# A change to a kernel

A Trainium2 kernel in Tile for eight cores. Each change is traced through the code before it is run; then its result is given, and at the end why.

## The inputs

From the reference program:

~~~python
kernel_name = 'mk_seq_preln_d1_jaxref_r8_125019'
_drawn_inputs = setup_float32
def setup_float32(seed: int=0):
    np.random.seed(seed)
    _w = jnp.asarray
    def _L0_attn_setup():
        import jax, jax.numpy as jnp
        import numpy as np
        B, S, HID = (1, 256, 512)
        NH, NKV = (32, 8)
        HD = HID // NH
        GROUPS = NH // NKV
        ROPE_THETA = 10000.0
        def _rope_cos_sin(seq_len, head_dim, dtype=jnp.float32):
            inv_freq = 1.0 / ROPE_THETA ** (jnp.arange(0, head_dim, 2, dtype=jnp.float32) / head_dim)
            t = jnp.arange(seq_len, dtype=jnp.float32)
            freqs = jnp.outer(t, inv_freq)
            emb = jnp.concatenate([freqs, freqs], axis=-1)
            return (jnp.cos(emb).astype(dtype), jnp.sin(emb).astype(dtype))
        def _rotate_half(x):
            x1, x2 = jnp.split(x, 2, axis=-1)
            return jnp.concatenate([-x2, x1], axis=-1)
        def _apply_rope(x, cos, sin):
            return x * cos[None, None] + _rotate_half(x) * sin[None, None]
        key = jax.random.key(0)
        k1, k2, k3, k4, k5 = jax.random.split(key, 5)
        return {'hidden_states': jax.random.normal(k1, (B, S, HID), jnp.float32), 'Wq': jax.random.normal(k2, (NH * HD, HID), jnp.float32) * 0.02, 'Wk': jax.random.normal(k3, (NKV * HD, HID), jnp.float32) * 0.02, 'Wv': jax.random.normal(k4, (NKV * HD, HID), jnp.float32) * 0.02, 'Wo': jax.random.normal(k5, (HID, NH * HD), jnp.float32) * 0.02}
    _L0_attn_in = _L0_attn_setup()
    def _L0_ffn_setup():
        import jax, jax.numpy as jnp
        import numpy as np
        HIDDEN = 512
        INTER = 1376
        key = jax.random.key(0)
        k0, k1, k2, k3 = jax.random.split(key, 4)
        scale_h = 1.0 / np.sqrt(HIDDEN)
        scale_i = 1.0 / np.sqrt(INTER)
        return {'x': jax.random.normal(k0, (4, 32, HIDDEN), dtype=jnp.float32), 'w_gate': jax.random.normal(k1, (INTER, HIDDEN), dtype=jnp.float32) * scale_h, 'w_up': jax.random.normal(k2, (INTER, HIDDEN), dtype=jnp.float32) * scale_h, 'w_down': jax.random.normal(k3, (HIDDEN, INTER), dtype=jnp.float32) * scale_i}
    _L0_ffn_in = _L0_ffn_setup()
    _d = {'L0_attn_hidden_states': _L0_attn_in['hidden_states'], 'L0_attn_Wq': _L0_attn_in['Wq'], 'L0_attn_Wk': _L0_attn_in['Wk'], 'L0_attn_Wv': _L0_attn_in['Wv'], 'L0_attn_Wo': _L0_attn_in['Wo'], 'L0_ffn_w_gate': _L0_ffn_in['w_gate'], 'L0_ffn_w_up': _L0_ffn_in['w_up'], 'L0_ffn_w_down': _L0_ffn_in['w_down']}
    _x0 = _d['L0_attn_hidden_states']
    _d['L0_attn_hidden_states'] = jax.random.normal(jax.random.fold_in(jax.random.key(0), 1), (2, 1024, 512), dtype=_x0.dtype)
    del _x0
    return _d
def setup_float32(seed=0):
    import zlib
    import numpy as np
    out = dict(_drawn_inputs(seed))
    spreads = {}
    factors = {'L0_attn_Wq': 8.0, 'L0_attn_Wk': 8.0, 'L0_attn_Wv': 2.691, 'L0_attn_Wo': 2.788}
    for name, (base, spread) in spreads.items():
        noise = np.random.default_rng([zlib.crc32(name.encode()), seed]).standard_normal(out[name].shape)
        drawn = base * np.exp(spread * noise) if base else spread * noise
        out[name] = jnp.asarray(drawn.astype(out[name].dtype))
    for name, factor in factors.items():
        out[name] = (out[name] * factor).astype(out[name].dtype)
    return out
def setup_inputs():
    return {k: jnp.asarray(v).astype(jnp.bfloat16) for k, v in setup_float32(0).items()}
~~~

## The kernel

This version passes the check below. Lines that stand in the diff are not repeated here, as marked.

~~~python
# ... lines 1 to 3 stand in the diff
from concourse.libnrt import PhysicalAddress, get_dma_mask_from_physical, logical_to_physical_core_id
F32 = mybir.dt.float32
BF = mybir.dt.bfloat16
FP = mybir.dt.float16
I32 = mybir.dt.int32
AF = mybir.ActivationFunctionType
OP = mybir.AluOpType
AX = mybir.AxisListType
NEG = -1.0e9
GUESS = 28.0
GROUPS = [list(range(8))]
def input_shard_spec():
    return {"L0_attn_hidden_states": ("core_a", None, None)}
def _tables():
    inv = 1.0 / 10000.0 ** (np.arange(0, 16, 2, dtype=np.float32) / 16.0)
    t = np.arange(1024, dtype=np.float32)
    fr = np.outer(t, inv)
    cos = np.concatenate([np.cos(fr), np.cos(fr)], -1)
    sin = np.concatenate([-np.sin(fr), np.sin(fr)], -1)
    cs = np.stack([cos, sin], 1).astype(np.float16)
    kcs = np.ascontiguousarray(cs.reshape(8, 128, 2, 16).transpose(1, 2, 0, 3))
    qcs = np.ascontiguousarray(cs.reshape(2, 128, 4, 2, 16).transpose(2, 1, 3, 0, 4))
    v = np.arange(32)
    p = np.arange(128)
    L = np.zeros((4, 128, 128), np.float32)
    for i in range(4):
        m = (4 * v[:, None] + i < p[None]) & (p[None] <= 4 * v[:, None] + i + 4)
        L[i] = np.tile(np.where(m, NEG, 0.0), (4, 1))
    R = np.tile(np.where(v[:, None] >= v[None], 1.0, 0.0), (4, 1))
    tt = np.arange(128)
    kk = np.arange(512)
    M = np.stack([np.where(kk[None] <= 4 * tt[:, None] + i, 0.0, NEG) for i in range(4)])
    bf = ml_dtypes.bfloat16
    return kcs, qcs, L.astype(bf), R.astype(bf), M.astype(bf), np.eye(128, dtype=np.float32)
def kernel(tc, ins, outs):
    nc = tc.nc
    x = ins["L0_attn_hidden_states"]
    wq, wk, wv, wo = (ins["L0_attn_W" + s] for s in "qkvo")
    wg, wu, wd = ins["L0_ffn_w_gate"], ins["L0_ffn_w_up"], ins["L0_ffn_w_down"]
    out = outs[0]
    pid = nc.partition_id()
    own = pid % 4
    kcs_h, qcs_h, L_h, R_h, M_h, eye = _tables()
    dram = lambda a, n: nc.inline_tensor(a, name=n)
    kcs_d, qcs_d = dram(kcs_h, "kcs_d"), dram(qcs_h, "qcs_d")
# ... lines 49 to 59 stand in the diff
        woT = sb.tile([128, 4, 512], BF, name="woT")
        wgT = sb.tile([128, 4, 1376], BF, name="wgT")
        wuT = sb.tile([128, 4, 1376], BF, name="wuT")
        wdT = sb.tile([128, 11, 512], BF, name="wdT")
        xk = sb.tile([128, 8, 512], BF, name="xk")
        xo = sb.tile([128, 2, 512], BF, name="xo")
        kcs = sb.tile([128, 2, 8, 16], FP, name="kcs")
        qcs = sb.tile([128, 2, 2, 16], FP, name="qcs")
        Lm = sb.tile([128, 128], BF, name="Lm")
        Rm = sb.tile([128, 32], BF, name="Rm")
# ... lines 70 to 76 stand in the diff
        nc.sync.dma_start_transpose(wqT[:], wq[:, :])
        nc.sync.dma_start_transpose(xT[:, :, 512:1024], x0[512:1024, :])
        nc.sync.dma_start_transpose(woT[:], wo[:, :])
        nc.sync.dma_start_transpose(wgT[:], wg[:, :])
# ... lines 81 to 216 stand in the diff
                else:
                    nc.vector.tensor_reduce(mx[:, kb:kb + 1], S[:], AX.X, OP.max)
# ... lines 219 to 331 stand in the diff
            dv = out.rearrange("b (c t i) h -> c t b i h", c=2, i=4)[c]
            for arm in tc.SwitchCoreId([mybir.EngineType.Pool, mybir.EngineType.SP], n=128):
                base = arm.logical - arm.logical % 8
                me = arm.logical % 8
                phys = [logical_to_physical_core_id(base + r, 0, trn_type="TRN2") for r in range(8)]
                masks = [get_dma_mask_from_physical(phys[r], phys[0]) for r in range(8)]
                if me:
                    pa = PhysicalAddress.from_phys(phys[0])
                    cc.remote_dma(rc[c][:, me, :], yo[c][:], remote_sem=cc.sems[c], pid=pa.pnc, routing_id=pa.rid, dma_engine_mask=masks[me])
                else:
                    cc.wait_entry_barrier(synchronizes=[rc[c][:]])
                    nc.sync.dma_start(out=dv[:, 0, 0, :], in_=yo[c][:])
# ... lines 344 to 361 stand in the diff
~~~

## The check

Each version is built for the chip and then run in the instruction-level simulator with its race detector on. The run must end, and the outputs must be finite and agree with the reference within bounds. A version can fail by a data race, a semaphore race, a deadlock, NaN or inf, wrong values, a read of memory that it has not written, or a refusal by the build. The simulator fills memory that was never written with NaN and refuses most reads of bytes that still belong to an earlier tile. Tile gives a tile its slot at its first write; tiles of one tag take their slots in the order in which the code first writes them, while other ready work may be reordered; a deadlock over slots is found when the kernel is built.

## Change 1, to the kernel above

~~~diff
--- before.py
+++ after.py
@@ -1,3 +1,4 @@
+from contextlib import ExitStack
 import numpy as np
 import ml_dtypes
 from concourse import bass, mybir
@@ -49,11 +50,17 @@
     L_d, R_d, M_d = dram(L_h, "L_d"), dram(R_h, "R_d"), dram(M_h, "M_d")
     eyef_d = dram(eye.astype(np.float16), "eyef_d")
     eyeb_d = dram(eye.astype(ml_dtypes.bfloat16), "eyeb_d")
-    from contextlib import ExitStack
     with ExitStack() as es:
         sb = es.enter_context(tc.sbuf_pool(name="sb", bufs=1))
         wk_ = es.enter_context(tc.sbuf_pool(name="wk", bufs=2))
-        sp = es.enter_context(tc.psum_pool(name="sp", bufs=2))
+        pp = es.enter_context(tc.sbuf_pool(name="pp", bufs=4))
+        sps = es.enter_context(tc.psum_pool(name="sps", bufs=3))
+        spo = es.enter_context(tc.psum_pool(name="spo", bufs=1))
+        spm = es.enter_context(tc.psum_pool(name="spm", bufs=1))
+        def wide(dt=F32):
+            return sps.tile([128, 2, 512 if dt == F32 else 1024], dt, name="S", tag="S")
+        def bank(shape, dt=F32):
+            return spm.tile(shape, dt, name="mp", tag="misc")
         xT = sb.tile([128, 4, 1024], BF, name="xT")
         wkvT = sb.tile([128, 4, 256], BF, name="wkvT")
         wqT = sb.tile([128, 4, 512], BF, name="wqT")
@@ -70,7 +77,9 @@
         Mk = sb.tile([128, 512], BF, name="Mk")
         idf = sb.tile([128, 128], FP, name="idf")
         idb = sb.tile([128, 128], BF, name="idb")
+        onesb = sb.tile([128, 128], BF, name="onesb")
         x0 = x[0]
+        nc.vector.memset(onesb[:], 1.0 / 512.0)
         nc.sync.dma_start_transpose(wkvT[:, :, 0:128], wk[:, :])
         nc.sync.dma_start_transpose(wkvT[:, :, 128:256], wv[:, :])
         nc.sync.dma_start_transpose(xT[:, :, 0:512], x0[0:512, :])
@@ -81,136 +90,152 @@
         nc.sync.dma_start_transpose(wuT[:], wu[:, :])
         nc.sync.dma_start_transpose(wdT[:, 0:10, :], wd[:, 0:1280])
         nc.sync.dma_start_transpose(wdT[:, 10:11, :], wd[:, 1248:1376])
-        nc.vector.memset(wdT[0:32, 10, :], 0.0)
+        nc.gpsimd.memset(wdT[0:32, 10, :], 0.0)
         xr = x0.rearrange("(k p) h -> p k h", p=128)
         nc.scalar.dma_start(xk[:, 0:4, :], xr[:, 0:4, :])
         nc.scalar.dma_start(xo[:], x0.rearrange("(c t four) h -> t c (four h)", c=2, four=4)[:, :, bass.ds(own * 512, 512)])
         nc.scalar.dma_start(xk[:, 4:8, :], xr[:, 4:8, :])
+        nc.gpsimd.dma_start(idf[:], eyef_d[:])
         nc.gpsimd.dma_start(kcs[:], kcs_d[:])
         nc.gpsimd.dma_start(qcs[:], qcs_d.rearrange("i t a c d -> t i (a c d)")[:, bass.ds(own, 1), :])
-        nc.gpsimd.dma_start(idf[:], eyef_d[:])
+        nc.gpsimd.dma_start(Mk[:], M_d.rearrange("i t k -> t i k")[:, bass.ds(own, 1), :])
+        nc.gpsimd.dma_start(Lm[:], L_d.rearrange("i t k -> t i k")[:, bass.ds(own, 1), :])
+        nc.gpsimd.dma_start(Rm[:], R_d[:])
         nc.gpsimd.dma_start(idb[:], eyeb_d[:])
-        nc.gpsimd.dma_start(Lm[:], L_d.rearrange("i t k -> t i k")[:, bass.ds(own, 1), :])
-        nc.gpsimd.dma_start(Mk[:], M_d.rearrange("i t k -> t i k")[:, bass.ds(own, 1), :])
-        nc.gpsimd.dma_start(Rm[:], R_d[:])
-        onesb = sb.tile([128, 128], BF, name="onesb")
-        nc.vector.memset(onesb[:], 1.0 / 512.0)
-        def rstd_of(var, n, name):
-            v = sb.tile([128, n], F32, name=name + "_v")
-            y = sb.tile([128, n], F32, name=name + "_y")
-            a = sb.tile([128, n], F32, name=name + "_a")
-            nc.vector.tensor_scalar(v[:], var, 1e-5, None, OP.add)
-            nc.vector.tensor_scalar(y[:].bitcast(I32), v[:].bitcast(I32), 1, None, OP.arith_shift_right)
-            nc.vector.tensor_scalar(y[:].bitcast(I32), y[:].bitcast(I32), -1, 0x5F3759DF, OP.mult, OP.add)
-            for _ in range(3):
-                nc.vector.tensor_tensor(a[:], y[:], y[:], OP.mult)
-                nc.vector.tensor_tensor(a[:], a[:], v[:], OP.mult)
-                nc.vector.tensor_scalar(a[:], a[:], -0.5, 1.5, OP.mult, OP.add)
-                nc.vector.tensor_tensor(y[:], y[:], a[:], OP.mult)
-            return y
+        KT = [sb.tile([128, 2, 512], FP, name=f"KT{b}") for b in range(2)]
+        V = [sb.tile([128, 4, 8, 32], BF, name=f"V{b}") for b in range(2)]
+        ktok = [sb.tile([128, 4, 8, 32], FP, name=f"ktok{b}") for b in range(2)]
+        qtok = [sb.tile([128, 32, 32], FP, name=f"qtok{c}") for c in range(2)]
+        qsel = [sb.tile([128, 2, 4, 32], FP, name=f"qsel{c}") for c in range(2)]
+        for b in range(2):
+            nc.gpsimd.memset(qtok[b][:], 0.0)
+            nc.gpsimd.memset(qsel[b][:], 0.0)
+            nc.gpsimd.memset(ktok[b][:], 0.0)
+            nc.gpsimd.memset(ktok[b][:, :, :, 16:17], 32.0)
+            nc.gpsimd.memset(V[b][:], 0.0)
+            nc.gpsimd.memset(V[b][:, :, :, 16:17], 1.0)
         def stats(src, n, name):
             st = sb.tile([128, n, 6], F32, name=name + "_st")
             mv = sb.tile([128, n, 2], F32, name=name + "_mv")
+            rs = sb.tile([128, n], F32, name=name + "_rs")
             for k in range(n):
                 nc.vector.bn_stats(st[:, k, :], src(k))
                 nc.vector.bn_aggr(mv[:, k, :], st[:, k, :])
-            return mv
-        wkvC = sb.tile([128, 4, 256], FP, name="wkvC")
-        wqC = sb.tile([128, 4, 512], FP, name="wqC")
-        for wT, wC, n in ((wkvT, wkvC, 256), (wqT, wqC, 512)):
-            mp = sp.tile([128, 512], F32, name="mp", tag="misc")
+            nc.gpsimd.tensor_scalar(rs[:], mv[:, :, 1], 1e-5, -0.5, OP.add, OP.pow)
+            return mv, rs
+        def weights_centred():
+            wC = sb.tile([128, 4, 256], FP, name="wkvC")
+            mp = bank([128, 512])
             for c in range(4):
-                nc.tensor.matmul(mp[:, 0:n], onesb[:], wT[:, c, :], start=c == 0, stop=c == 3)
-            nc.vector.tensor_tensor(wC[:], wT[:], mp[:, 0:n].unsqueeze(1).to_broadcast([128, 4, n]), OP.subtract)
-        mvo = stats(lambda k: xo[:, k, :], 2, "mvo")
-        rso = rstd_of(mvo[:, :, 1], 2, "rso")
-        xoT = sb.tile([128, 4, 256], BF, name="xoT")
-        xTv = xT[:].rearrange("p c (t four) -> p c t four", four=4)
-        KT = [sb.tile([128, 1024], FP, name=f"KT{h}") for h in range(2)]
-        V = sb.tile([128, 8, 8, 32], BF, name="V")
-        nc.gpsimd.memset(V[:], 0.0)
-        nc.gpsimd.memset(V[:, :, :, 16:17], 1.0)
-        def rope(src, dst, cs, shape):
-            n = shape
-            t1 = wk_.tile([128, 512], FP, name="ro1")
-            t2 = wk_.tile([128, 512], FP, name="ro2")
-            return t1, t2
-        def kv_group(b):
+                nc.tensor.matmul(mp[:, 0:256], onesb[:], wkvT[:, c, :], start=c == 0, stop=c == 3)
+            nc.vector.tensor_tensor(wC[:], wkvT[:], mp[:, 0:256].unsqueeze(1).to_broadcast([128, 4, 256]), OP.subtract)
+            return wC
+        def kv_block(b, wC, busy):
             ks = slice(4 * b, 4 * b + 4)
-            mv = stats(lambda k: xk[:, 4 * b + k, :], 4, f"mvk{b}")
-            rs = rstd_of(mv[:, :, 1], 4, f"rsk{b}")
-            kraw = wk_.tile([128, 4, 8, 16], FP, name="kraw")
+            mv, rs = stats(lambda k: xk[:, 4 * b + k, :], 4, f"k{b}")
+            yield
+            kraw = sb.tile([128, 4, 8, 16], FP, name=f"kraw{b}")
+            t1 = sb.tile([128, 4, 8, 16], FP, name=f"kt1{b}")
+            t2 = sb.tile([128, 4, 8, 16], FP, name=f"kt2{b}")
+            def project(pv, ks):
+                for n, k in enumerate(ks):
+                    kt = 4 * b + k
+                    for c in range(4):
+                        nc.tensor.matmul(pv[:, n, :], xT[:, c, kt * 128:(kt + 1) * 128], wC[:, c, :],
+                                         start=c == 0 and n % 2 == 0, stop=c == 3, skip_group_check=True)
+            def evac(pv, ks):
+                a, e = ks[0], ks[-1] + 1
+                n = e - a
+                for nn, k in enumerate(ks if not busy else ()):
+                    nc.scalar.activation(kraw[:, k], pv[:, nn, 0:128].rearrange("p (g d) -> p g d", d=16), AF.Identity, scale=rs[:, k:k + 1])
+                    nc.scalar.activation(V[b][:, k, :, 0:16], pv[:, nn, 128:256].rearrange("p (g d) -> p g d", d=16), AF.Identity, scale=rs[:, k:k + 1])
+                if busy:
+                    rb = rs[:, a:e].unsqueeze(2).to_broadcast([128, n, 128])
+                    nc.vector.tensor_tensor(kraw[:, a:e].rearrange("p k g d -> p k (g d)"), pv[:, 0:n, 0:128], rb, OP.mult)
+                    rb = rs[:, a:e].unsqueeze(2).unsqueeze(3).to_broadcast([128, n, 8, 16])
+                    nc.vector.tensor_tensor(V[b][:, a:e, :, 0:16], pv[:, 0:n, 128:256].rearrange("p k (g d) -> p k g d", d=16), rb, OP.mult)
+            if busy:
+                for ks2 in ((0, 1), (2, 3)):
+                    mp = bank([128, 2, 256])
+                    project(mp, ks2)
+                    yield
+                    evac(mp, ks2)
+            else:
+                S = wide()
+                pv = S[:].rearrange("p a (b n) -> p (a b) n", n=256)
+                project(pv, (0, 1, 2, 3))
+                evac(pv, (0, 1, 2, 3))
+            nc.vector.tensor_tensor(t1[:], kraw[:], kcs[:, 0, ks, :].unsqueeze(2).to_broadcast([128, 4, 8, 16]), OP.mult)
+            for d, s in ((slice(0, 8), slice(8, 16)), (slice(8, 16), slice(0, 8))):
+                nc.vector.tensor_tensor(t2[:, :, :, d], kraw[:, :, :, s], kcs[:, 1, ks, d].unsqueeze(2).to_broadcast([128, 4, 8, 8]), OP.mult)
+            nc.vector.tensor_tensor(ktok[b][:, :, :, 0:16], t1[:], t2[:], OP.add)
+            yield
+            tp = bank([128, 2, 4, 128], FP)
+            for h in range(2):
+                for k in range(4):
+                    nc.tensor.transpose(tp[:, h, k, :], ktok[b][:, k, 4 * h:4 * h + 4, :], idf[:])
+            yield
+            nc.vector.tensor_copy(KT[b][:], tp[:].rearrange("p h k t -> p h (k t)"))
+            yield
+        wq5 = wqT[:].rearrange("p k (h g j d) -> p k h j g d", h=2, g=4, j=4)
+        def transpose4(src, dt, idt, name):
+            tp = bank([128, 4, 128], dt)
             for k in range(4):
-                kt = 4 * b + k
-                mp = sp.tile([128, 512], F32, name="mp", tag="misc")
-                for c in range(4):
-                    nc.tensor.matmul(mp[:, 0:256], xT[:, c, kt * 128:(kt + 1) * 128], wkvC[:, c, :], start=c == 0, stop=c == 3)
-                nc.scalar.activation(kraw[:, k, :, :], mp[:, 0:128].rearrange("p (g d) -> p g d", d=16), AF.Identity, scale=rs[:, k:k + 1])
-                nc.scalar.activation(V[:, kt, :, 0:16], mp[:, 128:256].rearrange("p (g d) -> p g d", d=16), AF.Identity, scale=rs[:, k:k + 1])
-            kt_ = wk_.tile([128, 4, 8, 32], FP, name="ktok")
-            nc.gpsimd.memset(kt_[:], 0.0)
-            nc.gpsimd.memset(kt_[:, :, :, 16:17], 32.0)
-            t1 = wk_.tile([128, 4, 8, 16], FP, name="ro1")
-            t2 = wk_.tile([128, 4, 8, 16], FP, name="ro2")
-            cosb = kcs[:, 0, ks, :].unsqueeze(2).to_broadcast([128, 4, 8, 16])
-            nc.vector.tensor_tensor(t1[:], kraw[:], cosb, OP.mult)
-            for hf in range(2):
-                d = slice(8 * hf, 8 * hf + 8)
-                s = slice(8 - 8 * hf, 16 - 8 * hf)
-                nc.vector.tensor_tensor(t2[:, :, :, d], kraw[:, :, :, s], kcs[:, 1, ks, d].unsqueeze(2).to_broadcast([128, 4, 8, 8]), OP.mult)
-            nc.vector.tensor_tensor(kt_[:, :, :, 0:16], t1[:], t2[:], OP.add)
+                nc.tensor.transpose(tp[:, k, :], src[:, k * 128:(k + 1) * 128], idt[:])
+            yield
+            t = wk_.tile([128, 4, 128], dt, name=name)
+            nc.vector.tensor_copy(t[:], tp[:])
+            return t
+        def q_raw(c, mvo, rso):
+            xn = wk_.tile([128, 512], FP, name="xn")
+            nc.vector.tensor_scalar(xn[:], xo[:, c, :], mvo[:, c, 0:1], rso[:, c:c + 1], OP.subtract, OP.mult)
+            xnT = yield from transpose4(xn, FP, idf, "xnT")
+            return xnT
+        def q_block(c, xnT):
+            mp = bank([128, 32, 16])
             for h in range(2):
-                tp = sp.tile([128, 4, 128], FP, name="tp", tag="misc")
                 for k in range(4):
-                    nc.tensor.transpose(tp[:, k, :], kt_[:, k, 4 * h:4 * h + 4, :], idf[:])
-                nc.vector.tensor_copy(KT[h][:, b * 512:(b + 1) * 512], tp[:].rearrange("p k t -> p (k t)"))
-        def q_tok(c):
-            mp = sp.tile([128, 512], F32, name="mp", tag="misc")
-            nc.scalar.copy(xoT[:, :, c * 128:(c + 1) * 128], xTv[:, :, c * 128:(c + 1) * 128, bass.ds(own, 1)].rearrange("p c t o -> p c (t o)"))
-            for k in range(4):
-                nc.tensor.matmul(mp[:], xoT[:, k, c * 128:(c + 1) * 128], wqC[:, k, :], start=k == 0, stop=k == 3)
+                    nc.tensor.matmul(mp[:, 16 * h:16 * h + 16, :].rearrange("p (j g) d -> p j g d", g=4), xnT[:, k, :], wq5[:, k, h],
+                                     start=k == 0 and h == 0, stop=k == 3, skip_group_check=True)
+            yield
             qraw = wk_.tile([128, 32, 16], FP, name="qraw")
-            mph = mp[:].rearrange("p (h d) -> p h d", d=16)
-            nc.scalar.activation(qraw[:], mph, AF.Identity, scale=rso[:, c:c + 1])
             sq = wk_.tile([128, 32, 16], F32, name="sq")
-            nc.scalar.activation(sq[:], mph, AF.Square, scale=rso[:, c:c + 1])
-            q = wk_.tile([128, 2, 4, 4, 32], FP, name="qtok")
-            nc.gpsimd.memset(q[:], 0.0)
+            nc.scalar.copy(qraw[:], mp[:])
+            nc.scalar.activation(sq[:], mp[:], AF.Square)
+            yield
+            q = qtok[c]
             t1 = wk_.tile([128, 32, 16], FP, name="qo1")
             t2 = wk_.tile([128, 32, 16], FP, name="qo2")
             nc.vector.tensor_tensor(t1[:], qraw[:], qcs[:, 0, c, :].unsqueeze(1).to_broadcast([128, 32, 16]), OP.mult)
-            for hf in range(2):
-                d = slice(8 * hf, 8 * hf + 8)
-                s = slice(8 - 8 * hf, 16 - 8 * hf)
+            for d, s in ((slice(0, 8), slice(8, 16)), (slice(8, 16), slice(0, 8))):
                 nc.vector.tensor_tensor(t2[:, :, d], qraw[:, :, s], qcs[:, 1, c, d].unsqueeze(1).to_broadcast([128, 32, 8]), OP.mult)
-            for h in range(2):
-                hs = slice(16 * h, 16 * h + 16)
-                nc.vector.tensor_tensor(
-                    q[:, h, :, :, 0:16].rearrange("p j g d -> p g j d"),
-                    t1[:, hs, :].rearrange("p (g j) d -> p g j d", j=4),
-                    t2[:, hs, :].rearrange("p (g j) d -> p g j d", j=4), OP.add)
-            return q, sq
-        def guess_max(c, q, sq):
+            nc.vector.tensor_tensor(q[:, :, 0:16], t1[:], t2[:], OP.add)
             n2 = wk_.tile([128, 32], F32, name="n2")
             top = wk_.tile([128, 1], F32, name="top")
-            sel = wk_.tile([128, 2, 4, 4], F32, name="sel")
-            qs = wk_.tile([128, 2, 4, 4, 32], FP, name="qs")
+            sel = wk_.tile([128, 32], F32, name="sel")
+            qs = wk_.tile([128, 2, 4, 64], FP, name="qs")
             nc.vector.tensor_reduce(n2[:], sq[:], AX.X, OP.add)
             nc.vector.tensor_reduce(top[:], n2[:], AX.X, OP.max)
-            nc.vector.tensor_scalar(sel[:], n2[:].rearrange("p (h g j) -> p h j g", h=2, j=4), top[:], None, OP.is_ge)
-            nc.vector.tensor_tensor(qs[:], q[:], sel[:].unsqueeze(4).to_broadcast([128, 2, 4, 4, 32]), OP.mult)
+            nc.vector.scalar_tensor_tensor(qs[:].rearrange("p h j (g d) -> p (h j g) d", d=16), n2[:].unsqueeze(2).to_broadcast([128, 32, 16]), top[:],
+                                           q[:, :, 0:16], OP.is_ge, OP.mult)
             nc.vector.tensor_tensor(qs[:, :, 0:2], qs[:, :, 0:2], qs[:, :, 2:4], OP.add)
-            nc.vector.tensor_tensor(qs[:, :, 0], qs[:, :, 0], qs[:, :, 1], OP.add)
-            tp = sp.tile([128, 2, 128], FP, name="tps", tag="misc")
+            nc.vector.tensor_tensor(qsel[c][:, :, :, 0:16], qs[:, :, 0].rearrange("p h (g d) -> p h g d", d=16),
+                                    qs[:, :, 1].rearrange("p h (g d) -> p h g d", d=16), OP.add)
+            nc.vector.tensor_scalar(sel[:], n2[:], top[:], None, OP.is_ge)
+            yield
+            tp = bank([128, 2, 128], FP)
             for h in range(2):
-                nc.tensor.transpose(tp[:, h, :], qs[:, h, 0, :, :], idf[:])
+                nc.tensor.transpose(tp[:, h, :], qsel[c][:, h], idf[:])
+            yield
             qsT = wk_.tile([128, 2, 128], FP, name="qsT")
             nc.vector.tensor_copy(qsT[:], tp[:])
+            yield
             mx = wk_.tile([128, 2], F32, name="smx")
             for kb in range(c + 1):
-                S = sp.tile([128, 512], F32, name="Ss", tag="misc")
+                S = bank([128, 512])
                 for h in range(2):
-                    nc.tensor.matmul(S[:], qsT[:, h, :], KT[h][:, kb * 512:(kb + 1) * 512], start=h == 0, stop=h == 1)
+                    nc.tensor.matmul(S[:], qsT[:, h, :], KT[kb][:, h, :], start=h == 0, stop=h == 1)
+                yield
                 if kb == c:
                     tr = wk_.tile([128, 512], BF, name="trash")
                     nc.vector.tensor_tensor_reduce(tr[:], S[:], Mk[:], 1.0, NEG * 4, OP.add, OP.max, mx[:, kb:kb + 1])
@@ -219,113 +244,119 @@
             if c == 1:
                 nc.vector.tensor_tensor(mx[:, 0:1], mx[:, 0:1], mx[:, 1:2], OP.max)
             nc.vector.tensor_scalar(mx[:, 0:1], mx[:, 0:1], -1.0 / 32.0, GUESS / 8.0, OP.mult, OP.add)
-            nc.vector.tensor_scalar(q[:, :, :, :, 16], sel[:], mx[:, 0:1], -GUESS / 8.0, OP.mult, OP.add)
-        def q_transpose(q):
-            QT = []
+            nc.vector.tensor_scalar(q[:, :, 16], sel[:], mx[:, 0:1], -GUESS / 8.0, OP.mult, OP.add)
+            yield
+            QT = wk_.tile([128, 2, 4, 128], FP, name="QT")
+            tp = bank([128, 2, 4, 128], FP)
             for h in range(2):
-                tp = sp.tile([128, 4, 128], FP, name="tp", tag="misc")
                 for j in range(4):
-                    nc.tensor.transpose(tp[:, j, :], q[:, h, j, :, :], idf[:])
-                t = wk_.tile([128, 4, 128], FP, name=f"QT{h}")
-                nc.vector.tensor_copy(t[:], tp[:])
-                QT.append(t)
+                    nc.tensor.transpose(tp[:, h, j, :], q[:, 16 * h + 4 * j:16 * h + 4 * j + 4, :], idf[:])
+            yield
+            for h in range(2):
+                nc.vector.tensor_copy(QT[:, h], tp[:, h])
             return QT
-        def true_max(c, q, QT):
-            mx = wk_.tile([128, 2, 4, 4, 2], F32, name="mx")
-            for h in range(2):
+        class Attention:
+            def __init__(self, c, QT):
+                self.c, self.QT = c, QT
+                self.A = wk_.tile([128, 32, 16], FP, name="A")
+                self.P = {}
+                self.rounds = [(h, kt) for h in range(2) for kt in range(4 * c + 4)]
+            def W(self, kt):
+                return 128 - max(0, 32 * (kt - 4 * self.c))
+            def scores(self, h, kt):
+                W, QT = self.W(kt), self.QT
+                diag = kt >= 4 * self.c
+                S2 = [wide() for _ in range(2)]
+                for m in range(2 if diag else 1):
+                    for gg in range(4):
+                        r = slice(32 * gg, 32 * gg + 32)
+                        Sv = S2[gg // 2][:, gg % 2, 0:4 * W].rearrange("p (j w) -> p j w", w=W)
+                        if m == 0:
+                            nc.tensor.matmul(Sv, KT[kt // 4][r, h, (kt % 4) * 128:(kt % 4 + 1) * 128], QT[r, h, :, 128 - W:128],
+                                             start=True, stop=not diag, tile_position=(32 * gg, 0), skip_group_check=True)
+                        else:
+                            nc.tensor.matmul(Sv[:, :, 0:32], Lm[r, :], Rm[r, :].unsqueeze(1).to_broadcast([32, 4, 32]),
+                                             start=False, stop=True, tile_position=(32 * gg, 0), skip_group_check=True)
+                P = pp.tile([128, 4, 512], BF, name="P")
+                self.P[h, kt] = P
+                for gp in range(2):
+                    nc.scalar.activation(P[:, 2 * gp:2 * gp + 2, 0:4 * W], S2[gp][:, :, 0:4 * W], AF.Exp, scale=0.25)
+            def values(self, h, kt):
+                W = self.W(kt)
+                if kt == 0:
+                    self.O = spo.tile([128, 4, 128], F32, name="O")
+                P = self.P.pop((h, kt))
+                last = kt == 4 * self.c + 3
                 for gg in range(4):
-                    for jj in range(2):
-                        for kb in range(c + 1):
-                            S = sp.tile([128, 2, 512], F32, name="S", tag="S")
-                            for u in range(2):
-                                nc.tensor.matmul(S[:, u, :], QT[h][32 * gg:32 * gg + 32, 2 * jj + u, :],
-                                                 KT[h][32 * gg:32 * gg + 32, kb * 512:(kb + 1) * 512],
-                                                 start=True, stop=True, tile_position=(32 * gg, 0))
-                            if kb == c:
-                                for u in range(2):
-                                    tr = wk_.tile([128, 512], BF, name="trash")
-                                    nc.vector.tensor_tensor_reduce(tr[:], S[:, u, :], Mk[:], 1.0, NEG * 4, OP.add, OP.max, mx[:, h, 2 * jj + u, gg, kb:kb + 1])
-                            else:
-                                nc.vector.tensor_reduce(mx[:, h, 2 * jj:2 * jj + 2, gg, kb], S[:], AX.X, OP.max)
-            if c == 1:
-                nc.vector.tensor_tensor(mx[:, :, :, :, 0], mx[:, :, :, :, 0], mx[:, :, :, :, 1], OP.max)
-            nc.vector.tensor_scalar(q[:, :, :, :, 16], mx[:, :, :, :, 0], -1.0 / 32.0, None, OP.mult)
-        def attention(c, QT):
-            A = wk_.tile([128, 32, 16], FP, name="A")
-            for h in range(2):
-                O = sp.tile([128, 4, 128], F32, name="O", tag="O")
-                nkt = 4 * c + 4
-                for kt in range(nkt):
-                    t0 = max(0, 32 * (kt - 4 * c))
-                    W = 128 - t0
-                    diag = kt >= 4 * c
-                    P = wk_.tile([128, 4, 4, 128], BF, name="P")
-                    for gp in range(2):
-                        S = sp.tile([128, 2, 512], F32, name="S", tag="S")
-                        for u in range(2):
-                            gg = 2 * gp + u
-                            r = slice(32 * gg, 32 * gg + 32)
-                            Sv = S[:, u, 0:4 * W].rearrange("p (j w) -> p j w", w=W)
-                            nc.tensor.matmul(Sv, KT[h][r, kt * 128:(kt + 1) * 128], QT[h][r, :, t0:128],
-                                             start=True, stop=not diag, tile_position=(32 * gg, 0), skip_group_check=True)
-                            if diag:
-                                nc.tensor.matmul(Sv[:, :, 0:32], Lm[r, :], Rm[r, :].unsqueeze(1).to_broadcast([32, 4, 32]),
-                                                 start=False, stop=True, tile_position=(32 * gg, 0), skip_group_check=True)
-                        Pv = P[:].rearrange("p g j w -> p g (j w)")[:, 2 * gp:2 * gp + 2, 0:4 * W]
-                        nc.scalar.activation(Pv, S[:, :, 0:4 * W], AF.Exp, scale=0.25)
-                    for gg in range(4):
-                        Pg = P[:].rearrange("p g j w -> p g (j w)")[:, gg, 0:4 * W].rearrange("p (j w) -> p j w", w=W)
-                        nc.tensor.matmul(O[32 * gg:32 * gg + 32, :, t0:128], V[:, kt, 4 * h + gg, :], Pg,
-                                         start=kt == 0, stop=kt == nkt - 1, tile_position=(0, 32 * gg), skip_group_check=True)
-                Os = wk_.tile([128, 4, 128], BF, name="Os")
-                nc.vector.tensor_copy(Os[:], O[:])
-                tp = sp.tile([128, 4, 4, 32], BF, name="tpo", tag="misc")
+                    nc.tensor.matmul(self.O[32 * gg:32 * gg + 32, :, 128 - W:128], V[kt // 4][:, kt % 4, 4 * h + gg, :],
+                                     P[:, gg, 0:4 * W].rearrange("p (j w) -> p j w", w=W),
+                                     start=kt == 0, stop=last, tile_position=(0, 32 * gg), skip_group_check=True)
+                if last:
+                    self.Os = wk_.tile([128, 4, 128], BF, name="Os")
+                    nc.vector.tensor_copy(self.Os[:], self.O[:])
+                    return self.normalise(h, self.Os)
+            def normalise(self, h, Os):
+                tp = bank([128, 4, 4, 32], BF)
                 for j in range(4):
                     nc.tensor.transpose(tp[:, j, :, :], Os[:, j, :], idb[:])
+                yield
                 rl = wk_.tile([128, 4, 4], F32, name="rl")
                 nc.vector.reciprocal(rl[:], tp[:, :, :, 16])
-                nc.vector.tensor_tensor(A[:, 16 * h:16 * h + 16, :].rearrange("p (g j) d -> p j g d", j=4),
+                nc.vector.tensor_tensor(self.A[:, 16 * h:16 * h + 16, :].rearrange("p (g j) d -> p j g d", j=4),
                                         tp[:, :, :, 0:16], rl[:].unsqueeze(3).to_broadcast([128, 4, 4, 16]), OP.mult)
-            return A
-        def transpose4(src, dt, idt, name):
-            tp = sp.tile([128, 4, 128], dt, name="tp4", tag="misc")
-            for k in range(4):
-                nc.tensor.transpose(tp[:, k, :], src[:, k * 128:(k + 1) * 128], idt[:])
-            t = wk_.tile([128, 4, 128], dt, name=name)
-            nc.vector.tensor_copy(t[:], tp[:])
-            return t
-        def rest(c, A, yall):
-            AT = transpose4(A[:].rearrange("p h d -> p (h d)"), FP, idf, "AT")
-            mp = sp.tile([128, 512], F32, name="mp", tag="misc")
+                yield
+        def rest(c, A, yo, tail):
+            AT = yield from transpose4(A[:].rearrange("p h d -> p (h d)"), FP, idf, "AT")
+            mp = bank([128, 512])
             for k in range(4):
                 nc.tensor.matmul(mp[:], AT[:, k, :], woT[:, k, :], start=k == 0, stop=k == 3)
+            yield
             y = wk_.tile([128, 512], F32, name="y")
             nc.vector.tensor_tensor(y[:], mp[:], xo[:, c, :], OP.add)
-            mv = stats(lambda k: y[:], 1, f"mvy{c}")
-            rs = rstd_of(mv[:, :, 1], 1, f"rsy{c}")
+            mv, rs = stats(lambda k: y[:], 1, f"y{c}")
             yn = wk_.tile([128, 512], FP, name="yn")
             nc.vector.tensor_scalar(yn[:], y[:], mv[:, 0, 0:1], rs[:, 0:1], OP.subtract, OP.mult)
-            ynT = transpose4(yn[:], FP, idf, "ynT")
+            yield
+            ynT = yield from transpose4(yn, FP, idf, "ynT")
+            yield
             hT = wk_.tile([128, 11, 128], BF, name="hT")
-            for t0 in (0, 4, 8):
-                n = min(4, 11 - t0)
-                gp = sp.tile([128, 4, 128], F32, name="gp", tag="misc")
-                up = sp.tile([128, 4, 128], F32, name="up", tag="misc")
+            step = 4 if tail else 2
+            def gate_up(t0):
+                n = min(step, 11 - t0)
+                if tail:
+                    S = wide()
+                    gp, up = (S[:, i, 0:n * 128].rearrange("p (m t) -> p m t", t=128) for i in range(2))
+                else:
+                    S = bank([128, 4, 128])
+                    gp, up = S[:, 0:n], S[:, 2:2 + n]
                 for w, ps in ((wgT, gp), (wuT, up)):
                     for m in range(n):
                         s = 1248 if t0 + m == 10 else (t0 + m) * 128
                         for k in range(4):
-                            nc.tensor.matmul(ps[:, m, :], w[:, k, s:s + 128], ynT[:, k, :], start=k == 0 and m == 0,
-                                             stop=k == 3 and m == n - 1, skip_group_check=True)
+                            nc.tensor.matmul(ps[:, m, :], w[:, k, s:s + 128], ynT[:, k, :],
+                                             start=k == 0 and m == 0 and (tail or w is wgT), stop=k == 3, skip_group_check=True)
+                return n, gp, up
+            def act(t0, n, gp, up):
                 th = wk_.tile([128, 4, 128], F32, name="th")
                 a = wk_.tile([128, 4, 128], F32, name="sga")
-                nc.scalar.activation(th[:, 0:n, :], gp[:, 0:n, :], AF.Tanh, scale=0.5)
-                nc.vector.scalar_tensor_tensor(a[:, 0:n, :], th[:, 0:n, :], 1.0, gp[:, 0:n, :], OP.add, OP.mult)
-                nc.vector.scalar_tensor_tensor(hT[:, t0:t0 + n, :], a[:, 0:n, :], 0.5, up[:, 0:n, :], OP.mult, OP.mult)
-            mp = sp.tile([128, 512], F32, name="mp", tag="misc")
+                nc.scalar.activation(th[:, 0:n, :], gp, AF.Tanh, scale=0.5)
+                nc.vector.scalar_tensor_tensor(a[:, 0:n, :], th[:, 0:n, :], 1.0, gp, OP.add, OP.mult)
+                nc.vector.scalar_tensor_tensor(hT[:, t0:t0 + n, :], a[:, 0:n, :], 0.5, up, OP.mult, OP.mult)
+            if tail:
+                parts = [(t0, gate_up(t0)) for t0 in range(0, 11, step)]
+                for t0, p in parts:
+                    act(t0, *p)
+            else:
+                for t0 in range(0, 11, step):
+                    p = gate_up(t0)
+                    yield
+                    act(t0, *p)
+                    yield
+            mp = bank([128, 512])
             for m in range(11):
                 nc.tensor.matmul(mp[:], hT[:, m, :], wdT[:, m, :], start=m == 0, stop=m == 10)
-            nc.vector.tensor_tensor(yall[c][:], mp[:], y[:], OP.add)
+            yield
+            nc.vector.tensor_tensor(yo[c][:], mp[:], y[:], OP.add)
         yo = [sb.tile([128, 512], BF, name=f"yo{c}") for c in range(2)]
         rc = [sb.tile([128, 8, 512], BF, name=f"rc{c}") for c in range(2)]
         def send(cc, c):
@@ -344,18 +375,76 @@
                     cc.wait_inc(cc.sems[c], sum(bin(masks[r]).count("1") for r in range(1, 8)), acquire=[rc[c][:]])
                     nc.sync.dma_start(out=dv[:, 0, 1:4, :], in_=rc[c][:, 1:4, :])
                     nc.sync.dma_start(out=dv[:, 1, :, :], in_=rc[c][:, 4:8, :])
-        def heads(c):
-            q, sq = q_tok(c)
-            guess_max(c, q, sq)
-            return q_transpose(q)
-        kv_group(0)
-        QT0 = heads(0)
-        A0 = attention(0, QT0)
-        kv_group(1)
-        QT1 = heads(1)
-        with tc.collective(replica_groups=GROUPS, shared_outs=[rc[0][:], rc[1][:]], sems=2) as cc:
-            A1 = attention(1, QT1)
-            rest(0, A0, yo)
-            send(cc, 0)
-            rest(1, A1, yo)
-            send(cc, 1)
+        def run(g):
+            while True:
+                try:
+                    next(g)
+                except StopIteration as e:
+                    return e.value
+        class Filler:
+            def __init__(self):
+                self.q, self.out = [], {}
+            def add(self, key, g):
+                self.q.append((key, g))
+            def step(self):
+                if self.q:
+                    key, g = self.q[0]
+                    try:
+                        next(g)
+                    except StopIteration as e:
+                        self.out[key] = e.value
+                        self.q.pop(0)
+                        return True
+                    return True
+                return False
+            def drain(self):
+                while self.step():
+                    pass
+        wC = weights_centred()
+        mvo, rso = stats(lambda k: xo[:, k, :], 2, "xo")
+        xnT0 = run(q_raw(0, mvo, rso))
+        run(kv_block(0, wC, False))
+        QT0 = run(q_block(0, xnT0))
+        fill = Filler()
+        ENG = {mybir.EngineType.PE, mybir.EngineType.Activation, mybir.EngineType.DVE}
+        def attend(att, fill, per):
+            lag = []
+            for h, kt in att.rounds:
+                att.scores(h, kt)
+                lag.append((h, kt))
+                if len(lag) > 2:
+                    g = att.values(*lag.pop(0))
+                    if g is not None:
+                        fill.q.insert(0, (None, g))
+                for _ in range(per):
+                    fill.step()
+            return lag
+        def finish_values(att, fill, lag):
+            for p in lag:
+                g = att.values(*p)
+                fill.step()
+            return g
+        def side1():
+            yield from kv_block(1, wC, True)
+            xnT1 = yield from q_raw(1, mvo, rso)
+            return (yield from q_block(1, xnT1))
+        with tc.manual_schedule(engines=ENG):
+            att0 = Attention(0, QT0)
+            fill.add("QT1", side1())
+            lag = attend(att0, fill, 3)
+            g0 = finish_values(att0, fill, lag)
+            fill.drain()
+            QT1 = fill.out["QT1"]
+            with tc.collective(replica_groups=GROUPS, shared_outs=[rc[0][:], rc[1][:]], sems=2) as cc:
+                att1 = Attention(1, QT1)
+                def side0():
+                    yield from g0
+                    yield from rest(0, att0.A, yo, False)
+                    send(cc, 0)
+                fill.add("r0", side0())
+                lag = attend(att1, fill, 2)
+                g1 = finish_values(att1, fill, lag)
+                fill.drain()
+                run(g1)
+                run(rest(1, att1.A, yo, True))
+                send(cc, 1)
~~~

### Trace

1. The diff, hunk by hunk.
   - The import moves to the top.
   - Pool `sp` is replaced by `sps` (3), `spo` (1), `spm` (1) and an SBUF pool `pp` (4). `wide()` takes tag "S" and `bank()` takes tag "misc".
   - `onesb` is set earlier. The constant loads are reordered and one memset moves to Pool.
   - `KT`, `V`, `ktok`, `qtok` and `qsel` become per-block tiles, all but `KT` with Pool memsets.
   - `rstd_of` becomes a Pool `pow`.
   - K/V, Q, guess and `rest` become generators; attention becomes the class `Attention`, in which only `normalise` is one.
   - The tail becomes `Filler`, `attend`, `finish_values`, and a `manual_schedule` over PE, Activation and DVE.

2. PSUM space. A wide tile is 2 x 512 x 4 = 4096 bytes, two banks, and three slots give six. `O` is 4 x 128 x 4 = 2048 bytes, one bank. The misc tiles are at most 2048 bytes (`[128, 2, 4, 128]` FP is 1024 x 2), one bank. The sum is eight banks, exactly the 16 KiB per partition. It fits, but "misc" has a single slot.

3. Accumulation flags. In `project`, n = 0 starts and n = 1 does not, with both in one bank. The start of n = 0 clears the bank's bits, so the first matmul of n = 1 overwrites. The Trainium skill's PSUM page allows this first idiom for disjoint columns. In the wide view, n = 2 opens the second bank with its own start. `q_block` (h = 0 only) and the untailed `gate_up` (`tail or w is wgT`) follow the same rule. No stale sum arises.

4. Row tiles. In `scores`, gg = 0..3 go to `S2[gg // 2][:, gg % 2]`, which is four separate banks. The mask matmul of each gg returns to its own bank. Within a round no two row tiles share a bank. In `values`, the four gg go to four quadrants of `O`, and kt = 0 has W = 128 for both c, so all columns are started.

5. Head order. `wq5[:, k, h]` is (j g d), so the token layout is 16h + 4j + g. `q[:, 16h+4j : +4]` transposes to rows 32g + d. `KT` rows come from `ktok[:, k, 4h:4h+4]`, also 32g + d. `sel` and `n2` share q's order. `qs` folds j = 2,3 into 0,1 and then writes `qsel` columns 0:16, with the rest zeroed by a memset. Normalisation of `xn` replaces weight centring for Q. Values agree.

6. Operands. `pow` on Pool reads `mv` and writes `rs`, both in SBUF, so the PSUM rule is not touched. The Trainium skill does not say whether the op is accepted there. The busy `evac` takes one PSUM input and one SBUF broadcast. `scalar_tensor_tensor` in `act` has one PSUM input each time.

7. Wide slots. Each round writes two wide tiles and its two exps are emitted before the next round, so a third and fourth tile wait only on earlier emitted reads. The tail's three parts fill exactly three slots before `act` begins. `O` for h = 1 is first written after the `Os` copy. `P` has at most three tiles outstanding against four slots.

8. The misc slot under interleaving. `fill.q.insert(0, (None, g))` puts `normalise` before a generator that may be suspended. Can that happen while the suspended generator has a written misc tile whose readers are not yet emitted? The suspension points must be counted.

9. First attention, per = 3. `side1` yields as follows:
   - 1 after stats (closed).
   - 2 and 3 after projections (open).
   - 4 after rope (closed).
   - 5 after transposes (open).
   - 6 after the copy (closed).
   - 7 in `transpose4` (open).
   - 8 after the Q matmul (open).
   - 9 and 10 (closed).
   - 11 (open).
   - 12 (closed).
   - 13 and 14 after S (open).
   - 15 after `q[:, :, 16]` (closed).
   - 16 (open), then return.

   Round i pops round i - 2. The last h = 0 round is index 3, popped at round 5, after 5 x 3 = 15 steps. The state is yield 15, closed. The insertion is harmless: three steps run `normalise` to its end, and steps 16 and 17 finish `side1` in round 6.

10. Second attention, per = 2. The queue is empty after `fill.drain()`, then `side0` is added. Its first 19 yields are:
    - 1 in `g0` after `nc.tensor.transpose` (open).
    - 2 (closed).
    - 3 in the AT `transpose4` (open).
    - 4 after the `woT` matmuls (open).
    - 5 after `yn` (closed).
    - 6 in the ynT `transpose4` (open).
    - 7 the bare `yield` (closed).
    - Then for t0 = 0, 2, 4, 6, 8, 10, `p = gate_up(t0); yield` gives 8, 10, 12, 14, 16, 18 (open), and `act(t0, *p); yield` gives 9, 11, 13, 15, 17, 19 (closed).

11. The insertion there. Rounds are (0,0)..(0,7) at 0..7 and (1,0).. from 8. `values(0, 7)` has `last` true and is popped at round 9, when `lag` holds 7, 8, 9. It is called before that round's steps, so rounds 0..8 have made 9 x 2 = 18 steps. `side0` stands at yield 18: `gate_up(10)` has written its `S = bank([128, 4, 128])`, and `act(10, ...)` is not emitted.

12. Following it. Round 9, step 1 runs `normalise`: `tp = bank(...)` and four transposes on PE, needing the only misc slot. That slot is freed by the tanh and the two DVE reads of `act(10)`. Step 2 emits `nc.vector.reciprocal(rl[:], tp[...])` and the multiply. Round 10, step 1 ends `normalise`, and only step 2 emits `act(10)`.
    - PE order: the transposes wait for the release of S.
    - DVE order: the reciprocal waits for the transposes, and `act(10)`'s DVE reads stand behind it.
    - The release waits for those reads.

    This is a cycle. Could a reorder break it? Moving `act(10)` ahead of the reciprocal on DVE would, but the block is under `tc.manual_schedule(engines=ENG)`, with DVE in `ENG`; its name and use indicate that the written order holds on those engines. How the builder treats this is not printed beyond that.

13. The remainder. `drain` and then `run(g1)` come after `rest(0)` is finished, so no open tile is crossed there. `send` is emitted inside the collective, after `yo[0]`. The unchanged wait and increment lines remain.

14. Weighing. Values, banks and flags hold. The one fault is the slot cycle at round 9 of the second attention, and it does not depend on data or timing, given program order on DVE. The forecast is a deadlock over the misc slot, met while the kernel is built. The doubt left is whether the manual schedule truly fixes DVE order, and whether Pool `pow` is accepted.

Verdict before the run: it deadlocks (chance of passing: 10 in 100).

### Result

The version was refused by the build.

~~~text
AssertionError: tensor_scalar on nc.gpsimd: op0=add and op1=pow must each be one of bypass, add, subtract, mult, max, min, is_equal, is_gt, is_ge, is_le, is_lt, the Pool engine's TENSOR_SCALAR op set (neuron-cc: NCC_IXCG966 "Instruction engine check failed (Pool)"; a bit-vector op pair is a Vector-engine-only form there, NCC_IBIR766). not_equal and the bit-vector ops run on nc.vector.tensor_scalar; divide, pow, mod and abs_max on neither engine's tensor_scalar
~~~

## Trying a fix

The message names `op0=add and op1=pow` on `nc.gpsimd`: the line in `stats` that writes `rs`, which the change put in place of `rstd_of`. `pow` is outside Pool's set and is accepted on neither engine's `tensor_scalar`, so moving the line to Vector cures nothing. The repair must supply 1/sqrt(var + 1e-5) from accepted ops. The earlier shift seed and three Newton rounds do that inside `stats`, which serves every caller; the shift needs Vector. No other printed line uses `pow`. The refusal also hides step 12's slot cycle: `insert(0, ...)` puts `normalise` before `act(10)` while `gate_up(10)` holds the only misc slot. Queueing `normalise` behind the suspended generator with `append` closes that tile first and leaves the pools alone.

~~~diff
--- before.py
+++ after.py
@@ -122,5 +122,14 @@
                 nc.vector.bn_stats(st[:, k, :], src(k))
                 nc.vector.bn_aggr(mv[:, k, :], st[:, k, :])
-            nc.gpsimd.tensor_scalar(rs[:], mv[:, :, 1], 1e-5, -0.5, OP.add, OP.pow)
+            v = sb.tile([128, n], F32, name=name + "_v")
+            a = sb.tile([128, n], F32, name=name + "_a")
+            nc.vector.tensor_scalar(v[:], mv[:, :, 1], 1e-5, None, OP.add)
+            nc.vector.tensor_scalar(rs[:].bitcast(I32), v[:].bitcast(I32), 1, None, OP.arith_shift_right)
+            nc.vector.tensor_scalar(rs[:].bitcast(I32), rs[:].bitcast(I32), -1, 0x5F3759DF, OP.mult, OP.add)
+            for _ in range(3):
+                nc.vector.tensor_tensor(a[:], rs[:], rs[:], OP.mult)
+                nc.vector.tensor_tensor(a[:], a[:], v[:], OP.mult)
+                nc.vector.tensor_scalar(a[:], a[:], -0.5, 1.5, OP.mult, OP.add)
+                nc.vector.tensor_tensor(rs[:], rs[:], a[:], OP.mult)
             return mv, rs
         def weights_centred():
@@ -416,5 +425,5 @@
                     g = att.values(*lag.pop(0))
                     if g is not None:
-                        fill.q.insert(0, (None, g))
+                        fill.q.append((None, g))
                 for _ in range(per):
                     fill.step()
~~~

The Vector forms are those of the version that passed, and add only [128, n] SBUF tiles. With `append`, `side1` ends at step 17 of 24 and `side0` at step 21 of 32, so each h = 0 `normalise` still finishes in time and its `Os` keeps one of two slots. Only one misc tile is open at any time. The risk left is a further fault behind the refusal, such as the send arms inside `tc.manual_schedule` or another operand form. Chance of passing: 77 in 100.

The patched version passed the check.

The run confirms that the build accepts the shift and Newton form in `stats` and that the schedule with `append` builds and passes; the patched version was not run on a chip. Both hunks went in together, so no run shows that the second was needed. The patch cures the refusal. It gives up forming `rs` on Pool and the early turn of the h = 0 `normalise`; `Filler.step` could instead hold that generator until the misc tile is closed.

## Why change 1 failed

The deciding rule comes from the build's message: both ops of a Pool `tensor_scalar` must belong to that engine's op set, whatever the shape or order of the instruction. Before the change these lines were protected because `rstd_of` formed the root on `nc.vector` from `add`, a shift and `mult`. By the printed code the first refused call is likely `stats(lambda k: xo[:, k, :], 2, "xo")`, though the message does not name the call.

On a chip. The build refuses this version, so no program exists and nothing reaches a chip.

The trace in hindsight. Step 6 went wrong. It checked where the operands of the `pow` line lie and left open whether Pool takes the op. Step 14 then wrote "The one fault is the slot cycle" and kept `pow` only as a doubt. The printed change showed a new op on a new engine in place of a long `nc.vector` sequence. An op refused as it is built comes before any slot scheduling, so the ranking was wrong as well.

The counts in steps 9 to 12 hold on recount: 15 steps before the first insertion and 18 before the second, with `gate_up(10)` written and `act(10)` pending. The slot cycle is likely real, but no run showed it: the refusal came first, and the patched version queues `normalise` behind the suspended generator, so that order no longer occurs.

To carry over. When a change gives a `tensor_scalar` a new op or a new engine, check each op that it names against that engine's op set before tracing any schedule; a question left open there ranks ahead of a deadlock over slots.
